# A change to a kernel

A Trainium2 kernel in Tile for eight cores. Each change is traced through the code before it is run; then its result is given, and at the end why.

## The inputs

From the reference program:

~~~python
kernel_name = 'mk_adj_preln_d1_adj_512_981dc4'
_drawn_inputs = setup_float32
def setup_float32(seed: int = 0):
    np.random.seed(seed)
    _w = jnp.asarray
    def _rec_inputs():
        import jax
        import jax.numpy as jnp
        _gk = jax.random.key(0)
        x = 7.22e-05 + 1 * jax.random.normal(jax.random.fold_in(_gk, 1), (16, 1024, 512), jnp.float32)
        _a = jax.random.bernoulli(jax.random.fold_in(_gk, 2), 0.00390625, (16, 1024, 1024))
        _a = jnp.logical_or(_a, jnp.swapaxes(_a, -1, -2))
        _a = jnp.logical_or(_a, jnp.eye(1024, dtype=bool))
        _af = _a.astype(jnp.float32)
        _af = _af * jax.random.uniform(jax.random.fold_in(_gk, 3), (16, 1024, 1024), jnp.float32, 0.05, 1)
        adj = _af
        return x, adj
    x, adj = _rec_inputs()
    def _L0_gnn_setup():
        import jax, jax.numpy as jnp
        import numpy as np
        B, N, D = (8, 2048, 512)
        key = jax.random.key(0)
        ks = jax.random.split(key, 8)
        scale = 0.5 / np.sqrt(D)
        x = jax.random.normal(ks[0], (B, N, D), dtype=jnp.float32)
        adj = jax.random.uniform(ks[1], (B, N, N), dtype=jnp.float32)
        Wq_w = jax.random.normal(ks[2], (D, D), dtype=jnp.float32) * scale
        Wk_w = jax.random.normal(ks[3], (D, D), dtype=jnp.float32) * scale
        Wv_w = jax.random.normal(ks[4], (D, D), dtype=jnp.float32) * scale
        Wq_b = jnp.zeros((D,), dtype=jnp.float32)
        Wk_b = jnp.zeros((D,), dtype=jnp.float32)
        Wv_b = jnp.zeros((D,), dtype=jnp.float32)
        return {'x': x, 'adj': adj, 'Wq_w': Wq_w, 'Wq_b': Wq_b, 'Wk_w': Wk_w, 'Wk_b': Wk_b, 'Wv_w': Wv_w, 'Wv_b': Wv_b}
    _L0_gnn_all = _L0_gnn_setup()
    _L0_gnn_in = {k: v for k, v in _L0_gnn_all.items() if k in ('Wq_w', 'Wq_b', 'Wk_w', 'Wk_b', 'Wv_w', 'Wv_b', )}
    del _L0_gnn_all
    return {
        "x": x,
        "adj": adj,
        "L0_gnn_Wq_w": _L0_gnn_in["Wq_w"],
        "L0_gnn_Wq_b": _L0_gnn_in["Wq_b"],
        "L0_gnn_Wk_w": _L0_gnn_in["Wk_w"],
        "L0_gnn_Wk_b": _L0_gnn_in["Wk_b"],
        "L0_gnn_Wv_w": _L0_gnn_in["Wv_w"],
        "L0_gnn_Wv_b": _L0_gnn_in["Wv_b"],
    }
def setup_float32(seed=0):
    import zlib
    import numpy as np
    out = dict(_drawn_inputs(seed))
    spreads = {'L0_gnn_Wq_b': (0.0, 0.1), 'L0_gnn_Wk_b': (0.0, 0.1), 'L0_gnn_Wv_b': (0.0, 0.1)}
    factors = {}
    for name, (base, spread) in spreads.items():
        noise = np.random.default_rng([zlib.crc32(name.encode()), seed]).standard_normal(out[name].shape)
        drawn = base * np.exp(spread * noise) if base else spread * noise
        out[name] = jnp.asarray(drawn.astype(out[name].dtype))
    for name, factor in factors.items():
        out[name] = (out[name] * factor).astype(out[name].dtype)
    return out
def setup_inputs():
    return {k: jnp.asarray(v).astype(jnp.bfloat16) for k, v in setup_float32(0).items()}
~~~

## The kernel

This version passes the check below.

~~~python
from concourse import mybir, bass
from concourse.libnrt import ArmIdentity
from concourse.kernels.custom_comms.operand import get_peer_info
from concourse.masks import make_identity
BF = mybir.dt.bfloat16
F32 = mybir.dt.float32
ALU = mybir.AluOpType
AF = mybir.ActivationFunctionType
ET = mybir.EngineType
N, D, EPS = 1024, 512, 1e-5
P = "L0_gnn_"
def input_shard_spec():
    s = ("core_a", "core_b", "hbm")
    return {"x": (s, None, None), "adj": (s, None, None)}
def kernel(tc, ins, outs):
    nc = tc.nc
    x, adj, out = ins["x"], ins["adj"], outs[0]
    ov = out.rearrange("(r b) (t p) d -> r b t p d", r=8, p=128)
    pa = {}
    for k in range(128):
        a = ArmIdentity(k, n=128)
        pa[a.logical] = a.pa
    with (
        tc.tile_pool(name="const", bufs=1) as const,
        tc.tile_pool(name="recvp", bufs=1) as recvp,
        tc.tile_pool(name="work", bufs=2) as work,
        tc.tile_pool(name="small", bufs=4) as small,
        tc.tile_pool(name="psmm", bufs=4, space=bass.MemoryType.PSUM) as psmm,
        tc.tile_pool(name="psu", bufs=2, space=bass.MemoryType.PSUM) as psu,
        tc.tile_pool(name="psr", bufs=2, space=bass.MemoryType.PSUM) as psr,
    ):
        ident = const.tile([128, 128], BF, name="ident")
        make_identity(nc, ident[:])
        ones = const.tile([128, 1], BF, name="ones")
        nc.gpsimd.memset(ones[:], 1.0)
        mhalf = const.tile([128, 2], F32, name="mhalf")
        nc.gpsimd.memset(mhalf[:], -0.5)
        wq = const.tile([128, 4, D], BF, name="wq")
        wk = const.tile([128, 4, D], BF, name="wk")
        wv = const.tile([128, 4, D], BF, name="wv")
        bq = const.tile([128, 4], BF, name="bq")
        bv = const.tile([128, D], BF, name="bv")
        xt = [[const.tile([128, D], BF, name=f"x{b}_{t}") for t in range(8)] for b in range(2)]
        a4 = [[const.tile([128, 16, 256], BF, name=f"a4_{b}_{h}") for h in range(2)] for b in range(2)]
        recv = [recvp.tile([128, 7, D], BF, name=f"recv{k}") for k in range(8)]
        def load_x(b, t):
            nc.sync.dma_start(xt[b][t][:], x[b, t * 128:(t + 1) * 128, :])
        def load_a(b, h):
            for q in range(4):
                src = adj[b, h * 512:(h + 1) * 512, q * 256:(q + 1) * 256].rearrange("(p r) c -> r p c", r=32)
                nc.sync.dma_start(a4[b][h][q * 32:(q + 1) * 32], src)
        wqv = ins[P + "Wq_w"].rearrange("(c p) d -> p c d", p=128)
        wkv = ins[P + "Wk_w"].rearrange("(c p) d -> p c d", p=128)
        wvv = ins[P + "Wv_w"].rearrange("(c p) d -> p c d", p=128)
        load_x(0, 0)
        load_x(0, 1)
        for c in range(4):
            nc.sync.dma_start(wq[:, c, :], wqv[:, c, :])
            nc.sync.dma_start(wk[:, c, :], wkv[:, c, :])
            if c < 3:
                load_x(0, 2 + 2 * c)
                load_x(0, 3 + 2 * c)
        nc.sync.dma_start(bq[:], ins[P + "Wq_b"].rearrange("(c p) -> p c", p=128))
        nc.sync.dma_start(wv[:], wvv)
        load_a(0, 0)
        nc.sync.dma_start(bv[:], ins[P + "Wv_b"][None, :].to_broadcast([128, D]))
        load_a(0, 1)
        for t in range(8):
            load_x(1, t)
        load_a(1, 0)
        load_a(1, 1)
        m = const.tile([128, 4, D], BF, name="m")
        wvt = const.tile([128, 4, D], BF, name="wvt")
        cb = const.tile([128, 4], F32, name="cb")
        mv = [const.tile([128, 8, 2], F32, name=f"mv{b}") for b in range(2)]
        rs = [[const.tile([128, 2], F32, name=f"rs{b}_{g}") for g in range(4)] for b in range(2)]
        def stats(b):
            for g in range(4):
                for t in (2 * g, 2 * g + 1):
                    st = small.tile([128, 6], F32, name="st")
                    nc.vector.bn_stats(st[:], xt[b][t][:])
                    nc.vector.bn_aggr(mv[b][:, t, :], st[:])
                nc.gpsimd.tensor_scalar_add(rs[b][g][:], mv[b][:, 2 * g:2 * g + 2, 1], EPS)
                nc.gpsimd.tensor_tensor(rs[b][g][:], rs[b][g][:], mhalf[:], ALU.pow)
        def layernorm(b, t):
            hn = small.tile([128, D], BF, name="hn")
            nc.vector.tensor_scalar(hn[:], xt[b][t][:], mv[b][:, t, 0:1], rs[b][t // 2][:, t % 2:t % 2 + 1], ALU.subtract, ALU.mult)
            return hn
        def transpose_h(b, hT, eng):
            hv = hT[:].rearrange("p c (t q s) -> p c t q s", t=8, q=4)
            for T in range(8):
                hn = layernorm(b, T)
                ps = psmm.tile([128, 4, 128], BF, name="mm")
                for c in range(4):
                    nc.tensor.transpose(ps[:, c, :], hn[:, c * 128:(c + 1) * 128], ident[:])
                t0 = (T % 2) * 4
                for c in range(4):
                    src = ps[:, c, :].rearrange("p (t s) -> p t s", t=4)
                    if eng == "act":
                        nc.scalar.activation(hv[:, c, t0:t0 + 4, T // 2, :], src, AF.Relu)
                    else:
                        nc.vector.tensor_scalar_max(hv[:, c, t0:t0 + 4, T // 2, :], src, 0.0)
        def make_m():
            for dc in range(4):
                ps = psmm.tile([128, D], F32, name="mm")
                for oc in range(4):
                    nc.tensor.matmul(ps[:], wq[:, oc, dc * 128:(dc + 1) * 128], wk[:, oc, :], start=oc == 0, stop=oc == 3)
                nc.scalar.copy(m[:, dc, :], ps[:])
            for dc in range(4):
                ps = psr.tile([128, 1], F32, name="rsum")
                for oc in range(4):
                    nc.tensor.matmul(ps[:], wk[:, oc, dc * 128:(dc + 1) * 128], bq[:, oc:oc + 1], start=oc == 0, stop=oc == 3)
                nc.scalar.copy(cb[:, dc:dc + 1], ps[:])
        def make_wvt():
            for oc in range(4):
                ps = psmm.tile([128, 4, 128], BF, name="mm")
                for dc in range(4):
                    nc.tensor.transpose(ps[:, dc, :], wv[:, oc, dc * 128:(dc + 1) * 128], ident[:])
                nc.scalar.copy(wvt[:, :, oc * 128:(oc + 1) * 128], ps[:])
        def make_g(hT, gT, ib):
            hv = hT[:].rearrange("p c (t q s) -> p c q t s", t=8, q=4)
            for ec in range(4):
                ps = psmm.tile([128, 512], F32, name="mm")
                for dc in range(4):
                    nc.tensor.matmul(ps[:], m[:, dc, ec * 128:(ec + 1) * 128], hv[:, dc, ib * 2:ib * 2 + 2],
                                     start=dc == 0, stop=dc == 3)
                nc.scalar.activation(gT[:, ec, ib * 512:(ib + 1) * 512], ps[:], AF.Identity, bias=cb[:, ec:ec + 1])
        def make_v(hT, v):
            for t in range(8):
                ps = psmm.tile([128, D], F32, name="mm")
                for dc in range(4):
                    nc.tensor.matmul(ps[:], hT[:, dc, t * 128:(t + 1) * 128], wvt[:, dc, :], start=dc == 0, stop=dc == 3)
                nc.vector.tensor_tensor(v[:, t, :], ps[:], bv[:], ALU.add)
        def transpose_a(b, h, at):
            for t in range(8):
                nc.vector.transpose(at[:, t, :].rearrange("p (a r) -> p a r", r=32), a4[b][h][:, :, t * 32:(t + 1) * 32])
        def scores(hT, gT, at, w, h):
            for t in range(8):
                ps = psmm.tile([128, 512], F32, name="mm")
                for dc in range(4):
                    nc.tensor.matmul(ps[:], hT[:, dc, t * 128:(t + 1) * 128], gT[:, dc, h * 512:(h + 1) * 512],
                                     start=dc == 0, stop=dc == 3)
                e = small.tile([128, 512], BF, name="e")
                nc.scalar.activation(e[:], ps[:], AF.Exp)
                nc.vector.tensor_tensor(w[:, t, :], e[:], at[:, t, :], ALU.mult)
        def attend(b, h, w, v):
            for k in range(4):
                T = h * 4 + k
                u = psu.tile([128, D], F32, name="u")
                r = psr.tile([128, 1], F32, name="rsum")
                for t in range(8):
                    lhs = w[:, t, k * 128:(k + 1) * 128]
                    nc.tensor.matmul(u[:], lhs, v[:, t, :], start=t == 0, stop=t == 7)
                    nc.tensor.matmul(r[:], lhs, ones[:], start=t == 0, stop=t == 7)
                ri = small.tile([128, 1], F32, name="ri")
                nc.vector.reciprocal(ri[:], r[:])
                nc.vector.scalar_tensor_tensor(xt[b][T][:], u[:], ri[:], xt[b][T][:], ALU.mult, ALU.add)
        def exchange(b):
            with tc.collective(replica_groups=[list(range(8))], sems=8, alternate_barrier_sems=True, shared_outs=[r[:] for r in recv]) as cc:
                for arm in tc.SwitchCoreId([ET.Pool, ET.SP], n=128):
                    rank = arm.logical % 8
                    base = arm.logical - rank
                    if rank == 0:
                        cc.wait_entry_barrier(synchronizes=[recv[0][:]])
                        tot = sum(bin(get_peer_info(pa[base + r], pa[base]).peer_dma_mask).count("1") for r in range(1, 8))
                        for k in range(8):
                            nc.sync.dma_start(ov[0, b, k], xt[b][k][:])
                            cc.wait_inc(cc.sems[k], tot, acquire=[recv[k][:]])
                            nc.sync.dma_start(ov[1:8, b, k].rearrange("r p d -> p r d"), recv[k][:])
                    else:
                        to = get_peer_info(arm.pa, pa[base])
                        for k in range(8):
                            cc.remote_dma(recv[k][:, rank - 1, :], xt[b][k][:], remote_sem=cc.sems[k], pid=to.peer_pid,
                                          routing_id=to.peer_routing_id, dma_engine_mask=to.peer_dma_mask)
        stats(0)
        make_m()
        for b in range(2):
            hT = work.tile([128, 4, N], BF, name="hT", bufs=1)
            gT = work.tile([128, 4, N], BF, name="gT", bufs=1)
            v = work.tile([128, 8, D], BF, name="v")
            transpose_h(b, hT, "act" if b == 0 else "dve")
            if b == 0:
                make_wvt()
                stats(1)
            make_g(hT, gT, 0)
            make_g(hT, gT, 1)
            at = []
            w = []
            for h in range(2):
                at.append(work.tile([128, 8, 512], BF, name="at"))
                transpose_a(b, h, at[h])
                if h == 0:
                    make_v(hT, v)
            for h in range(2):
                w.append(work.tile([128, 8, 512], BF, name="w"))
                scores(hT, gT, at[h], w[h], h)
            for h in range(2):
                attend(b, h, w[h], v)
            exchange(b)
~~~

## The check

Each version is built for the chip and then run in the instruction-level simulator with its race detector on. The run must end, and the outputs must be finite and agree with the reference within bounds. A version can fail by a data race, a semaphore race, a deadlock, NaN or inf, wrong values, a read of memory that it has not written, or a refusal by the build. The simulator fills memory that was never written with NaN and refuses most reads of bytes that still belong to an earlier tile. Tile gives a tile its slot at its first write; tiles of one tag take their slots in the order in which the code first writes them, while other ready work may be reordered; a deadlock over slots is found when the kernel is built.

## Change 1, to the kernel above

~~~diff
--- before.py
+++ after.py
@@ -9,9 +9,10 @@
 ET = mybir.EngineType
 N, D, EPS = 1024, 512, 1e-5
 P = "L0_gnn_"
+ALL = [list(range(8))]
 def input_shard_spec():
     s = ("core_a", "core_b", "hbm")
-    return {"x": (s, None, None), "adj": (s, None, None)}
+    return {"x": (s, None, None), "adj": (s, None, None), P + "Wk_w": (None, s)}
 def kernel(tc, ins, outs):
     nc = tc.nc
     x, adj, out = ins["x"], ins["adj"], outs[0]
@@ -29,16 +30,19 @@
         tc.tile_pool(name="psu", bufs=2, space=bass.MemoryType.PSUM) as psu,
         tc.tile_pool(name="psr", bufs=2, space=bass.MemoryType.PSUM) as psr,
     ):
+        warm = const.tile([128, 512], BF, name="warm")
+        nc.vector.memset(warm[:], 0.0)
         ident = const.tile([128, 128], BF, name="ident")
         make_identity(nc, ident[:])
         ones = const.tile([128, 1], BF, name="ones")
-        nc.gpsimd.memset(ones[:], 1.0)
-        mhalf = const.tile([128, 2], F32, name="mhalf")
-        nc.gpsimd.memset(mhalf[:], -0.5)
+        nc.vector.memset(ones[:], 1.0)
+        mhalf = const.tile([128, 4], F32, name="mhalf")
+        nc.vector.memset(mhalf[:], -0.5)
         wq = const.tile([128, 4, D], BF, name="wq")
-        wk = const.tile([128, 4, D], BF, name="wk")
+        wks = const.tile([128, 4, 64], BF, name="wks")
         wv = const.tile([128, 4, D], BF, name="wv")
         bq = const.tile([128, 4], BF, name="bq")
+        bqr = const.tile([128, 4, 128], BF, name="bqr")
         bv = const.tile([128, D], BF, name="bv")
         xt = [[const.tile([128, D], BF, name=f"x{b}_{t}") for t in range(8)] for b in range(2)]
         a4 = [[const.tile([128, 16, 256], BF, name=f"a4_{b}_{h}") for h in range(2)] for b in range(2)]
@@ -52,16 +56,14 @@
         wqv = ins[P + "Wq_w"].rearrange("(c p) d -> p c d", p=128)
         wkv = ins[P + "Wk_w"].rearrange("(c p) d -> p c d", p=128)
         wvv = ins[P + "Wv_w"].rearrange("(c p) d -> p c d", p=128)
-        load_x(0, 0)
-        load_x(0, 1)
-        for c in range(4):
-            nc.sync.dma_start(wq[:, c, :], wqv[:, c, :])
-            nc.sync.dma_start(wk[:, c, :], wkv[:, c, :])
-            if c < 3:
-                load_x(0, 2 + 2 * c)
-                load_x(0, 3 + 2 * c)
+        for t in (0, 2, 4, 6):
+            load_x(0, t)
+        nc.sync.dma_start(wks[:], wkv)
         nc.sync.dma_start(bq[:], ins[P + "Wq_b"].rearrange("(c p) -> p c", p=128))
+        nc.sync.dma_start(wq[:], wqv)
         nc.sync.dma_start(wv[:], wvv)
+        for t in (1, 3, 5, 7):
+            load_x(0, t)
         load_a(0, 0)
         nc.sync.dma_start(bv[:], ins[P + "Wv_b"][None, :].to_broadcast([128, D]))
         load_a(0, 1)
@@ -69,94 +71,121 @@
             load_x(1, t)
         load_a(1, 0)
         load_a(1, 1)
-        m = const.tile([128, 4, D], BF, name="m")
+        ms = const.tile([128, 5, 64], BF, name="ms")
+        m = const.tile([128, 5, 8, 64], BF, name="m")
         wvt = const.tile([128, 4, D], BF, name="wvt")
         cb = const.tile([128, 4], F32, name="cb")
         mv = [const.tile([128, 8, 2], F32, name=f"mv{b}") for b in range(2)]
         rs = [[const.tile([128, 2], F32, name=f"rs{b}_{g}") for g in range(4)] for b in range(2)]
-        def stats(b):
-            for g in range(4):
-                for t in (2 * g, 2 * g + 1):
-                    st = small.tile([128, 6], F32, name="st")
-                    nc.vector.bn_stats(st[:], xt[b][t][:])
-                    nc.vector.bn_aggr(mv[b][:, t, :], st[:])
-                nc.gpsimd.tensor_scalar_add(rs[b][g][:], mv[b][:, 2 * g:2 * g + 2, 1], EPS)
-                nc.gpsimd.tensor_tensor(rs[b][g][:], rs[b][g][:], mhalf[:], ALU.pow)
-        def layernorm(b, t):
+        hT = [const.tile([128, 4, N], BF, name=f"hT{b}") for b in range(2)]
+        def dummies(n):
+            ps = psu.tile([128, 512], F32, name="u")
+            for _ in range(n):
+                nc.tensor.matmul(ps[:], warm[:, 0:128], warm[:], start=True, stop=True)
+        def stats(b, ts, g):
+            for t in ts:
+                st = small.tile([128, 6], F32, name="st")
+                nc.vector.bn_stats(st[:], xt[b][t][:])
+                nc.vector.bn_aggr(mv[b][:, t, :], st[:])
+            nc.gpsimd.tensor_scalar_add(rs[b][g][:], mv[b][:, ts[0]:ts[1] + 1:ts[1] - ts[0], 1], EPS)
+            nc.gpsimd.tensor_tensor(rs[b][g][:], rs[b][g][:], mhalf[:, 0:2], ALU.pow)
+        def norm(b, t, g, k):
             hn = small.tile([128, D], BF, name="hn")
-            nc.vector.tensor_scalar(hn[:], xt[b][t][:], mv[b][:, t, 0:1], rs[b][t // 2][:, t % 2:t % 2 + 1], ALU.subtract, ALU.mult)
+            nc.vector.tensor_scalar(hn[:], xt[b][t][:], mv[b][:, t, 0:1], rs[b][g][:, k:k + 1], ALU.subtract, ALU.mult)
             return hn
-        def transpose_h(b, hT, eng):
-            hv = hT[:].rearrange("p c (t q s) -> p c t q s", t=8, q=4)
-            for T in range(8):
-                hn = layernorm(b, T)
-                ps = psmm.tile([128, 4, 128], BF, name="mm")
-                for c in range(4):
-                    nc.tensor.transpose(ps[:, c, :], hn[:, c * 128:(c + 1) * 128], ident[:])
-                t0 = (T % 2) * 4
-                for c in range(4):
-                    src = ps[:, c, :].rearrange("p (t s) -> p t s", t=4)
-                    if eng == "act":
-                        nc.scalar.activation(hv[:, c, t0:t0 + 4, T // 2, :], src, AF.Relu)
-                    else:
-                        nc.vector.tensor_scalar_max(hv[:, c, t0:t0 + 4, T // 2, :], src, 0.0)
-        def make_m():
-            for dc in range(4):
-                ps = psmm.tile([128, D], F32, name="mm")
+        def transpose_h(b, T, hn):
+            hv = hT[b][:].rearrange("p c (t q s) -> p c t q s", t=8, q=4)
+            ps = psmm.tile([128, 4, 128], BF, name="mm")
+            for c in range(4):
+                nc.tensor.transpose(ps[:, c, :], hn[:, c * 128:(c + 1) * 128], ident[:])
+            t0 = (T % 2) * 4
+            nc.scalar.activation(hv[:, :, t0:t0 + 4, T // 2, :], ps[:].rearrange("p c (t s) -> p c t s", t=4), AF.Relu)
+        def make_ms():
+            nc.vector.tensor_copy(bqr[:], bq[:].unsqueeze(2).to_broadcast([128, 4, 128]))
+            ps = psmm.tile([128, 5, 64], F32, name="mm")
+            for dc in range(5):
                 for oc in range(4):
-                    nc.tensor.matmul(ps[:], wq[:, oc, dc * 128:(dc + 1) * 128], wk[:, oc, :], start=oc == 0, stop=oc == 3)
-                nc.scalar.copy(m[:, dc, :], ps[:])
-            for dc in range(4):
-                ps = psr.tile([128, 1], F32, name="rsum")
-                for oc in range(4):
-                    nc.tensor.matmul(ps[:], wk[:, oc, dc * 128:(dc + 1) * 128], bq[:, oc:oc + 1], start=oc == 0, stop=oc == 3)
-                nc.scalar.copy(cb[:, dc:dc + 1], ps[:])
+                    lhs = bqr[:, oc, :] if dc == 4 else wq[:, oc, dc * 128:(dc + 1) * 128]
+                    nc.tensor.matmul(ps[:, dc, :], lhs, wks[:, oc, :], start=oc == 0, stop=oc == 3)
+            nc.scalar.copy(ms[:], ps[:])
+        def gather_m():
+            with tc.collective(replica_groups=ALL, sems=1, shared_outs=[m[:]]) as cc:
+                inc = cc.remote_dma_broadcast_einops(m[:], ms[:], remote_sem=cc.sems[0], repeat="R p c f -> S p c R f")
+                cc.wait_inc(cc.sems[0], 16, acquire=[m[:]])
+        def make_cb():
+            for ec in range(4):
+                ps = psmm.tile([128, 128], BF, name="mm")
+                nc.tensor.transpose(ps[:], m[:, 4, 2 * ec:2 * ec + 2, :].rearrange("p r f -> p (r f)"), ident[:])
+                nc.scalar.copy(cb[:, ec:ec + 1], ps[:, 0:1])
         def make_wvt():
             for oc in range(4):
                 ps = psmm.tile([128, 4, 128], BF, name="mm")
                 for dc in range(4):
                     nc.tensor.transpose(ps[:, dc, :], wv[:, oc, dc * 128:(dc + 1) * 128], ident[:])
                 nc.scalar.copy(wvt[:, :, oc * 128:(oc + 1) * 128], ps[:])
-        def make_g(hT, gT, ib):
-            hv = hT[:].rearrange("p c (t q s) -> p c q t s", t=8, q=4)
+        def make_g(b, gT, ib):
+            hv = hT[b][:].rearrange("p c (t q s) -> p c q t s", t=8, q=4)
             for ec in range(4):
                 ps = psmm.tile([128, 512], F32, name="mm")
                 for dc in range(4):
-                    nc.tensor.matmul(ps[:], m[:, dc, ec * 128:(ec + 1) * 128], hv[:, dc, ib * 2:ib * 2 + 2],
+                    nc.tensor.matmul(ps[:], m[:, dc, 2 * ec:2 * ec + 2, :].rearrange("p r f -> p (r f)"), hv[:, dc, ib * 2:ib * 2 + 2],
                                      start=dc == 0, stop=dc == 3)
                 nc.scalar.activation(gT[:, ec, ib * 512:(ib + 1) * 512], ps[:], AF.Identity, bias=cb[:, ec:ec + 1])
-        def make_v(hT, v):
-            for t in range(8):
+        def make_v(b, v, ts):
+            for t in ts:
                 ps = psmm.tile([128, D], F32, name="mm")
                 for dc in range(4):
-                    nc.tensor.matmul(ps[:], hT[:, dc, t * 128:(t + 1) * 128], wvt[:, dc, :], start=dc == 0, stop=dc == 3)
+                    nc.tensor.matmul(ps[:], hT[b][:, dc, t * 128:(t + 1) * 128], wvt[:, dc, :], start=dc == 0, stop=dc == 3)
                 nc.vector.tensor_tensor(v[:, t, :], ps[:], bv[:], ALU.add)
-        def transpose_a(b, h, at):
-            for t in range(8):
-                nc.vector.transpose(at[:, t, :].rearrange("p (a r) -> p a r", r=32), a4[b][h][:, :, t * 32:(t + 1) * 32])
-        def scores(hT, gT, at, w, h):
-            for t in range(8):
-                ps = psmm.tile([128, 512], F32, name="mm")
-                for dc in range(4):
-                    nc.tensor.matmul(ps[:], hT[:, dc, t * 128:(t + 1) * 128], gT[:, dc, h * 512:(h + 1) * 512],
-                                     start=dc == 0, stop=dc == 3)
-                e = small.tile([128, 512], BF, name="e")
+        def transpose_a(b, q):
+            at = work.tile([128, 8, 256], BF, name="at", bufs=3)
+            for t in range(0, 8, 2):
+                src = a4[b][q // 2][:, (q % 2) * 8:(q % 2) * 8 + 8, t * 32:(t + 2) * 32].rearrange("p a (t s) -> p t a s", t=2)
+                nc.vector.transpose(at[:, t:t + 2, :].rearrange("p t (a r) -> p t a r", r=32), src)
+            return at
+        def scores(b, gT, at, i0, n):
+            w = work.tile([128, 8, n], BF, name="w", bufs=3)
+            k = 512 // n
+            o = i0 % 256
+            for t0 in range(0, 8, k):
+                ps = psmm.tile([128, k, n], F32, name="mm")
+                for t in range(k):
+                    for dc in range(4):
+                        nc.tensor.matmul(ps[:, t, :], hT[b][:, dc, (t0 + t) * 128:(t0 + t + 1) * 128], gT[:, dc, i0:i0 + n],
+                                         start=dc == 0, stop=dc == 3)
+                e = small.tile([128, k, n], BF, name="e", bufs=3)
                 nc.scalar.activation(e[:], ps[:], AF.Exp)
-                nc.vector.tensor_tensor(w[:, t, :], e[:], at[:, t, :], ALU.mult)
-        def attend(b, h, w, v):
-            for k in range(4):
-                T = h * 4 + k
+                nc.vector.tensor_tensor(w[:, t0:t0 + k, :], e[:], at[:, t0:t0 + k, o:o + n], ALU.mult)
+            return w
+        def attend(b, w, v, i0, n):
+            for k in range(n // 128):
+                T = i0 // 128 + k
                 u = psu.tile([128, D], F32, name="u")
                 r = psr.tile([128, 1], F32, name="rsum")
                 for t in range(8):
                     lhs = w[:, t, k * 128:(k + 1) * 128]
+                    nc.tensor.matmul(r[:], lhs, ones[:], start=t == 0, stop=t == 7)
                     nc.tensor.matmul(u[:], lhs, v[:, t, :], start=t == 0, stop=t == 7)
-                    nc.tensor.matmul(r[:], lhs, ones[:], start=t == 0, stop=t == 7)
                 ri = small.tile([128, 1], F32, name="ri")
                 nc.vector.reciprocal(ri[:], r[:])
                 nc.vector.scalar_tensor_tensor(xt[b][T][:], u[:], ri[:], xt[b][T][:], ALU.mult, ALU.add)
+        def flip_h1():
+            hrT = const.tile([128, 16, 2, 4, 32], BF, name="hrT")
+            for g in range(4):
+                stats(1, (2 * g, 2 * g + 1), g)
+            for T in range(8):
+                hn = norm(1, T, T // 2, T % 2)
+                hr = small.tile([128, D], BF, name="hr", bufs=2)
+                nc.scalar.activation(hr[:], hn[:], AF.Relu)
+                nc.vector.transpose(hrT[:, :, T % 2, T // 2, :], hr[:].rearrange("p (e s) -> p e s", s=32))
+            dst = hT[1][:].rearrange("p c (u q z) -> p c u q z", u=2, q=4)
+            src = hrT[:].rearrange("p (c e) u a s -> p e c u (a s)", e=4)
+            for q in range(4):
+                for e in range(4):
+                    for u in range(2):
+                        nc.sync.dma_start(dst[e * 32:(e + 1) * 32, :, u, q, :], src[q * 32:(q + 1) * 32, e, :, u, :])
         def exchange(b):
-            with tc.collective(replica_groups=[list(range(8))], sems=8, alternate_barrier_sems=True, shared_outs=[r[:] for r in recv]) as cc:
+            with tc.collective(replica_groups=ALL, sems=8, alternate_barrier_sems=True, shared_outs=[r[:] for r in recv]) as cc:
                 for arm in tc.SwitchCoreId([ET.Pool, ET.SP], n=128):
                     rank = arm.logical % 8
                     base = arm.logical - rank
@@ -172,28 +201,52 @@
                         for k in range(8):
                             cc.remote_dma(recv[k][:, rank - 1, :], xt[b][k][:], remote_sem=cc.sems[k], pid=to.peer_pid,
                                           routing_id=to.peer_routing_id, dma_engine_mask=to.peer_dma_mask)
-        stats(0)
-        make_m()
-        for b in range(2):
-            hT = work.tile([128, 4, N], BF, name="hT", bufs=1)
-            gT = work.tile([128, 4, N], BF, name="gT", bufs=1)
-            v = work.tile([128, 8, D], BF, name="v")
-            transpose_h(b, hT, "act" if b == 0 else "dve")
-            if b == 0:
-                make_wvt()
-                stats(1)
-            make_g(hT, gT, 0)
-            make_g(hT, gT, 1)
-            at = []
-            w = []
-            for h in range(2):
-                at.append(work.tile([128, 8, 512], BF, name="at"))
-                transpose_a(b, h, at[h])
-                if h == 0:
-                    make_v(hT, v)
-            for h in range(2):
-                w.append(work.tile([128, 8, 512], BF, name="w"))
-                scores(hT, gT, at[h], w[h], h)
-            for h in range(2):
-                attend(b, h, w[h], v)
-            exchange(b)
+        def new_gv():
+            return (work.tile([128, 4, N], BF, name="gT", bufs=1), work.tile([128, 8, D], BF, name="v"))
+        with tc.manual_schedule(engines={ET.PE}):
+            dummies(10)
+            for g, ts in enumerate(((0, 2), (4, 6))):
+                stats(0, ts, g)
+            for g, ts in enumerate(((0, 2), (4, 6))):
+                for k, t in enumerate(ts):
+                    transpose_h(0, t, norm(0, t, g, k))
+            make_ms()
+            gather_m()
+            make_wvt()
+            for g, ts in enumerate(((1, 3), (5, 7))):
+                stats(0, ts, g + 2)
+            g0, v0 = new_gv()
+            make_v(0, v0, range(4))
+            for g, ts in enumerate(((1, 3), (5, 7))):
+                for k, t in enumerate(ts):
+                    transpose_h(0, t, norm(0, t, g + 2, k))
+            make_v(0, v0, range(4, 8))
+            make_cb()
+            make_g(0, g0, 0)
+            make_g(0, g0, 1)
+            w0 = scores(0, g0, transpose_a(0, 0), 0, 256)
+            w1 = scores(0, g0, transpose_a(0, 1), 256, 256)
+            attend(0, w0, v0, 0, 256)
+            flip_h1()
+            w2 = scores(0, g0, transpose_a(0, 2), 512, 256)
+            attend(0, w1, v0, 256, 256)
+            w3 = scores(0, g0, transpose_a(0, 3), 768, 256)
+            attend(0, w2, v0, 512, 256)
+            g1, v1 = new_gv()
+            make_g(1, g1, 0)
+            attend(0, w3, v0, 768, 256)
+            make_g(1, g1, 1)
+            exchange(0)
+            w0 = scores(1, g1, transpose_a(1, 0), 0, 256)
+            make_v(1, v1, range(8))
+            w1 = scores(1, g1, transpose_a(1, 1), 256, 256)
+            attend(1, w0, v1, 0, 256)
+            w2 = scores(1, g1, transpose_a(1, 2), 512, 256)
+            attend(1, w1, v1, 256, 256)
+            a3 = transpose_a(1, 3)
+            w3 = scores(1, g1, a3, 768, 128)
+            attend(1, w2, v1, 512, 256)
+            w4 = scores(1, g1, a3, 896, 128)
+            attend(1, w3, v1, 768, 128)
+            attend(1, w4, v1, 896, 128)
+            exchange(1)
~~~

### Trace

1. The hunks in order.
 - Spec: `P + "Wk_w": (None, s)` gives each core 64 columns of Wk. `ALL` names the replica group.
 - Constants: `warm`, `wks` [128,4,64] and `bqr` are new. `mhalf` widens to 4, and two memsets move to VectorE.
 - Loads: even x tiles come first, then `wks`, `bq`, `wq`, `wv`, then odd x tiles.
 - Tiles: `ms` [128,5,64], `m` [128,5,8,64] and two const `hT`.
 - Functions: `dummies` (tag u), `stats`/`norm` by pairs, one wide Relu per `transpose_h`, `make_ms`, `gather_m` (one semaphore), and `make_cb` by transpose.
 - Attention: `transpose_a` by quarter (at, bufs 3), `scores` (w, bufs 3; e, bufs 3), `attend` with r before u, and `flip_h1` (hr, hrT, 32 DMAs).
 - Main: PE in manual order, two batches written out.

2. Does SBUF still fit? Bytes per partition:
 - const: 1024 + 256 + 2 + 16 + 4096 + 512 + 4096 + 8 + 1024 + 1024 + 16384 + 32768 + 640 + 5120 + 4096 + 16 + 128 + 64 + 16384 + 8192 = 95850.
 - recv: 8×7168 = 57344. work: gT 8192, v 16384, at 12288, w 12288, making 49152.
 - small: st 96, hn 4096, ri 16, e 3072, hr 2048, making 9328.
 - The sum is 211674. Padding small tiles to 32 bytes adds about 422, giving 212096. The Trainium skill gives about 208 KiB usable, 212992. It fits by roughly 896 bytes, leaving aside any scratch in `make_identity`, whose lines are not printed.
 - PSUM is 4 + 2 + 2 = 8 banks. The widest tile is [128,512] F32, 2048 bytes.

3. Do several groups in one bank spoil each other? `make_ms` fills `ps[:, dc, :]` with four matmuls, then starts the next dc. The start at dc=1 clears bits over the bank, but dc=0 is already finished and its data stays. The last dc=4 ends at 320 floats, 1280 bytes. `scores` finishes each `t` before the next in the same way: k=2 at n=256, k=4 at n=128. No partial sum is open when another group starts.

4. Is M right? Core R computes `ms[p,dc,f]` = sum over o of Wq[o, dc*128+p]·Wk[o, R*64+f]. The slice dc=4 uses `bqr`, bq repeated in 128 columns, so every partition holds the bias row. `m[:, dc, 2*ec:2*ec+2, :]` merges to columns ec*128 to ec*128+127 once the ranks are gathered. `make_cb` transposes slice 4 and takes column 0, giving cb[ec*128+j] on partition j. The algebra agrees with the old `make_m`, provided the gather is complete.

5. Is the gather complete when `m` is read? The lines are:
 `inc = cc.remote_dma_broadcast_einops(m[:], ms[:], remote_sem=cc.sems[0], repeat="R p c f -> S p c R f")`
 `cc.wait_inc(cc.sems[0], 16, acquire=[m[:]])`
 The pattern makes all 8 sources write one slot R each in every destination's `m`, raising the same `cc.sems[0]`. The call's result `inc` is never used; the wait takes a literal 16. By the name, `inc` is the amount the receiver should expect.

6. Can 16 be the whole amount? `exchange` adds the set bits of each sender's `peer_dma_mask` over 7 peers to get `tot`, so increments add per source. The Trainium skill says a DMA increments its semaphore by 16 because up to 16 engines post their shares separately, and only the full count says all data landed. If each source contributes 16, the receiver gets 8×16 = 128. If the broadcast gives only two engines to each destination, 8×2 = 16 and the literal is exact. The body of the broadcast is not printed, so this alternative stays open, though it would make the unused name odd.

7. With 128 arriving, what does the wait admit? The first 16 increments may come from any mix: 16 from one rank, or two from each of eight. The skill warns that two DMAs in flight on one semaphore let a threshold pass on the later one's early completions. The wait is therefore met by different increments in different orders, and up to 112 more come unordered with it. After it, `make_cb` and `make_g(0, g0, 0)` read all eight R slots of `m` while slots may still be unwritten. The ambiguous wait precedes those reads.

8. Is the split order of `hT[0]` safe? Row T*128+tt*32+s goes to column ((T%2)*4+tt)*128+(T//2)*32+s. `make_v(0, v0, range(4))` reads columns 0..511, filled only by T = 0, 2, 4, 6, exactly those transposed first. T = 7 fills t=4..7, q=3, before `range(4, 8)`.

9. Does `flip_h1` build the same layout? VectorE transposes 32×32 blocks, so `hrT[q*32+s, E, u, a, j]` = h[T*128+q*32+j, E*32+s], with u=T%2, a=T//2. With E=c*4+e, each DMA sends partitions q*32.. to e*32.. and column u*512+q*128+a*32+j. That equals step 8's column with tt=q. Four q, four e and two u cover all 8192 bytes of each row of `hT[1]` before `make_g(1, g1, 0)`.

10. Does `transpose_a` keep indices? For q=3, the slice is a4[b][1], a = 8..15, so rows 768..1023. Both sides are [128,2,8,32]. `scores` at 896 uses o=128 of `a3`, and at 768 uses o=0. Both lie inside 256.

11. Can slots lock? On the last trips w2, w3 and w4 occupy three slots, and w1's reader `attend(1, w1, ...)` comes before w3 is read. `gT` has one slot; g1 is written after the last `scores(0, g0, ...)`. `dummies` leaves tag u without a reader, so it frees after its tenth matmul. `stats` slices such as 5:8:2 give two columns, matching `mhalf[:, 0:2]`. No cycle appears.

12. Layouts, slots and banks hold. The single serious doubt is the literal 16 on a semaphore raised by eight senders, with `inc` discarded. If the total exceeds 16, the simulator should meet the ambiguous wait first and stale `m` second. The forecast is a semaphore race, with a pass left only for the case in which the broadcast total really is 16.

Verdict before the run: it fails with a semaphore race (chance of passing: 24 in 100).

### Result

The version passed the check.

## Why change 1 passed

A near version was refused by the build:

~~~text
AssertionError: matmul: the stationary operand (lhsT) lowers to [[2560, 128], [320, 2], [1, 64]], which must be a [K, M] pattern with exactly one free dimension (got 3 dims including the partition dim); slice or rearrange lhsT so its free dims merge (the compiler back end: "RHS AP can only have one free dimension")
~~~

From that version to this one:

~~~diff
--- before.py
+++ after.py
@@ -73,5 +73,5 @@
         load_a(1, 1)
         ms = const.tile([128, 5, 64], BF, name="ms")
-        m = const.tile([128, 8, 5, 64], BF, name="m")
+        m = const.tile([128, 5, 8, 64], BF, name="m")
         wvt = const.tile([128, 4, D], BF, name="wvt")
         cb = const.tile([128, 4], F32, name="cb")
@@ -111,10 +111,10 @@
         def gather_m():
             with tc.collective(replica_groups=ALL, sems=1, shared_outs=[m[:]]) as cc:
-                inc = cc.remote_dma_broadcast_einops(m[:], ms[:], remote_sem=cc.sems[0], repeat="R p c f -> S p R c f")
+                inc = cc.remote_dma_broadcast_einops(m[:], ms[:], remote_sem=cc.sems[0], repeat="R p c f -> S p c R f")
                 cc.wait_inc(cc.sems[0], 16, acquire=[m[:]])
         def make_cb():
             for ec in range(4):
                 ps = psmm.tile([128, 128], BF, name="mm")
-                nc.tensor.transpose(ps[:], m[:, 2 * ec:2 * ec + 2, 4, :], ident[:])
+                nc.tensor.transpose(ps[:], m[:, 4, 2 * ec:2 * ec + 2, :].rearrange("p r f -> p (r f)"), ident[:])
                 nc.scalar.copy(cb[:, ec:ec + 1], ps[:, 0:1])
         def make_wvt():
@@ -129,5 +129,5 @@
                 ps = psmm.tile([128, 512], F32, name="mm")
                 for dc in range(4):
-                    nc.tensor.matmul(ps[:], m[:, 2 * ec:2 * ec + 2, dc, :], hv[:, dc, ib * 2:ib * 2 + 2],
+                    nc.tensor.matmul(ps[:], m[:, dc, 2 * ec:2 * ec + 2, :].rearrange("p r f -> p (r f)"), hv[:, dc, ib * 2:ib * 2 + 2],
                                      start=dc == 0, stop=dc == 3)
                 nc.scalar.activation(gT[:, ec, ib * 512:(ib + 1) * 512], ps[:], AF.Identity, bias=cb[:, ec:ec + 1])
@@ -154,5 +154,5 @@
                         nc.tensor.matmul(ps[:, t, :], hT[b][:, dc, (t0 + t) * 128:(t0 + t + 1) * 128], gT[:, dc, i0:i0 + n],
                                          start=dc == 0, stop=dc == 3)
-                e = small.tile([128, k, n], BF, name="e")
+                e = small.tile([128, k, n], BF, name="e", bufs=3)
                 nc.scalar.activation(e[:], ps[:], AF.Exp)
                 nc.vector.tensor_tensor(w[:, t0:t0 + k, :], e[:], at[:, t0:t0 + k, o:o + n], ALU.mult)
~~~

The easiest place to break was the layout of `m`, because every block of gathered columns becomes a stationary operand. The message states the rule: lhsT must be a [K, M] pattern with exactly one free dimension.

In the near version `m` was [128, 8, 5, 64], and `m[:, 2 * ec:2 * ec + 2, dc, :]` took two ranks 5×64 = 320 elements apart, each 64 long. That is the printed `[[2560, 128], [320, 2], [1, 64]]`, which cannot merge. The message says `matmul:` and gives no line. `make_g` passed this slice to `matmul` as lhsT. `make_cb` transposed a slice of the same pattern, and the Trainium skill's page on TensorE says a transpose is a matmul in transpose mode, so its line may be the one refused.

Now `m` is [128, 5, 8, 64]. The two ranks lie 64 apart and are 64 long, so `.rearrange("p r f -> p (r f)")` yields one run of 128. The push follows the layout with `repeat="R p c f -> S p c R f"`, so core R's columns land in slot R of every slice.

The remaining differing line, `bufs=3` for `e`, has no part in the message. The pool's four slots would add 1024 bytes to step 2's count, more than the roughly 896 left.

The gather is also closed. This `repeat=` broadcast is a push in which each of 8 senders adds 2 to every receiver's semaphore, 16 in all. `cc.wait_inc(cc.sems[0], 16, acquire=[m[:]])` therefore announces the full total. The call itself holds no engine; this core's later reads and writes of `m` wait for the count.

On a chip. No chip run of this version is shown, and a pass in the simulator leaves that open.

The trace in hindsight. Step 6 chose the wrong one of its two cases: "If each source contributes 16, the receiver gets 8×16 = 128". The product is right but the condition does not hold. It carried a plain DMA's completion count, and the mask count in `exchange`, over to a broadcast whose accounting is its own. The step itself worked out that 8×2 = 16 makes the literal exact, then set that aside because `inc` is unused. An unused name is no evidence about a count.

Step 7's "up to 112 more" and the verdict in step 12 rest on this and are false. All 16 increments are needed, so no partial set meets the wait, and step 7's reads of slots still unwritten cannot happen.

What the printed code did show is that the literal is divisible evenly among eight ranks and that `acquire=[m[:]]` covers the whole gathered tile. The figure of 2 per sender is not printed in the kernel.

Step 4 noted that two ranks merge into 128 columns but treated this only as algebra. It did not check that the stride 64 equals the run of 64, which makes the stationary operand legal. The byte sum in step 2 recounts correctly.

To carry over. When a gathered tile feeds a matmul as lhsT, check that the rank stride equals the run length so the free dims merge into one. For a broadcast's wait, count increments per sender by that collective's own rule, not by a plain DMA's 16.
